# A change to a kernel

A Trainium2 kernel in raw Bass for eight cores. Each change is traced through the code before it is run; then its result is given, and at the end why.

## The inputs

From the reference program:

~~~python
kernel_name = 'mk_vit_tower_d1_tok_img768_r4_cf57db'
~~~

The reference program's inputs, by name, type and shape, before any split over the cores:

~~~text
x: float32 [32, 96, 96, 3]
L0_tok_W: float32 [768, 192]
L0_tok_b: float32 [192]
L0_tok_emb_table: float32 [38, 192]
L0_attn_w_qkv: float32 [576, 192]
L0_attn_w_proj: float32 [192, 192]
L0_attn_b_proj: float32 [192]
L0_ffn_ln1_g: float32 [192]
L0_ffn_ln1_b: float32 [192]
L0_ffn_in_proj_w: float32 [576, 192]
L0_ffn_in_proj_b: float32 [576]
L0_ffn_out_proj_w: float32 [192, 192]
L0_ffn_out_proj_b: float32 [192]
L0_ffn_ln2_g: float32 [192]
L0_ffn_ln2_b: float32 [192]
L0_ffn_router_w: float32 [8, 192]
L0_ffn_router_b: float32 [8]
L0_ffn_w1: float32 [8, 192, 768]
L0_ffn_b1: float32 [8, 768]
L0_ffn_w2: float32 [8, 768, 192]
L0_ffn_b2: float32 [8, 192]
~~~

## The kernel

This version passes the check below. Parts that the changes do not touch are left out, as marked.

~~~python
from contextlib import ExitStack
import numpy as np
import concourse.bass as bass
from concourse import mybir
F32 = mybir.dt.float32
ALU = mybir.AluOpType
ACT = mybir.ActivationFunctionType
AX = mybir.AxisListType
CORES, IMAGES, GRID, PATCH, D = 8, 32, 6, 16, 192
OWN = IMAGES // CORES
OTHERS = IMAGES - OWN
NPATCH = GRID * GRID
TOK = NPATCH + 1
S = TOK + 1
# ... lines 15 to 18 left out
KB = D // 2
OT = 2
PER = OWN // OT
OR = PER * S
XT = 8
XR = OTHERS * NPATCH // XT
# ... lines 25 to 30 stand in the diff
NU = H // HU
NG = NU // 2
R = HU * S
UW = 64
# ... lines 35 to 40 stand in the diff
SHIFT = 13.0 / ALPHA / BETA
STEP = 0.25 * ALPHA * BETA
GROUPS = 4
E, DFF = 8, 768
FC = DFF // 128
EU = E * FC
RING = 12
H_BANKS = 6
# ... lines 49 to 60 stand in the diff
BIG = 3.0e38
CHUNK_TILES = 2
CHUNK_IMAGES = CHUNK_TILES * XR // NPATCH
CHUNKS = [(0, OWN, 0, OT)] + [(OWN + i * CHUNK_IMAGES, CHUNK_IMAGES, OT + i * CHUNK_TILES, CHUNK_TILES)
# ... lines 65 to 69 left out
HALF_ROWS = [slice(0, 64), slice(64, 128)]
# ... lines 71 to 86 left out
C_HEAD = C_W + 1
# ... lines 88 to 92 left out
def build(nc, pat_own, pat_oth, w_tok, pos, b_tok, consts, wqk1, wv1, wproj1, bproj1, wqk2, bq2, bk2, wv2, bv2,
          wproj2, bproj2, affine, affine2, router, b_router, w1, w2, b1, b2, pick, out):
    with ExitStack() as ctx:
        embedding = ExitStack()
        scoring = ExitStack()
        def sb(name, shape, stack=ctx):
            return stack.enter_context(nc.sbuf_tensor(f"{name}_sb", shape, F32))
        def sem(name):
            return ctx.enter_context(nc.semaphore(name))
        def sems(name, n):
            return [sem(f"{name}{i}") for i in range(n)]
# ... lines 104 to 109 left out
        embedding.close()
        X = [sb(f"x_{s}", [128, NP, S]) for s in range(OWN)]
        V = [sb(f"v_{s}", [128, NP, S]) for s in range(OWN)]
# ... lines 113 to 120 stand in the diff
        kt = sb("kt", [128, NG, KEY_IMAGES, HALVES, S], scoring)
        xt = sb("xt", [KB, 2, COLS], scoring)
        ex = sb("ex", [R, UNITS, S], scoring)
        scoring_end = nc.sbuf_base
        scoring.close()
        w2t = sb("w2t", [128, E, FC * D])
        nt = sb("nt", [KB, OT, NG, OR])
# ... lines 128 to 131 left out
        xd = sb("xd", [OR, OT, KC, 2, 64])
        hacc = sb("hacc", [OR, OT, D])
        stat2 = sb("stat2", [OR, OT, 6])
        mv2 = sb("mv2", [OR, OT, 2])
        ve2, veu = sb("ve2", [OR, OT]), sb("veu", [OR, OT])
        rs2, rsu = sb("rs2", [OR, OT]), sb("rsu", [OR, OT])
# ... lines 138 to 146 stand in the diff
        top2 = sb("top2", [OR, OT, 8])
        lrep = sb("lrep", [OR, OT, 2 * E])
        chosen = sb("chosen", [OR, OT, E])
        pe8 = sb("pe8", [OR, OT, E])
        psel = sb("psel", [OR, OT, E])
        psum1 = sb("psum1", [OR, OT])
        pinv1 = sb("pinv1", [OR, OT])
        cmb = sb("cmb", [OR, OT, E])
        yt = sb("yt", [128, KC, OWN_COLS])
        outs = sb("outs", [OR, OT, D])
# ... lines 157 to 165 left out
        wcol = cst[0:R, C_W:C_W + 1]
        sel = [cst[0:R, C_SEL + SUM_ROWS - (b + 1) * HU:C_SEL + 2 * SUM_ROWS - (b + 1) * HU] for b in range(len(BATCHES))]
        head = [cst[:, C_HEAD + h:C_HEAD + h + 1] for h in range(HU)]
        minus_half = cst[:, C_HALF:C_HALF + 1]
# ... lines 170 to 183 stand in the diff
        br = sb("br", [OR, E])
        b1t = sb("b1t", [128, E, FC])
        b2t = sb("b2t", [128, D])
        pickt = sb("pickt", [128, E, 128])
# ... lines 188 to 207 left out
        ps = ctx.enter_context(nc.psum_tensor("ps", [128, 8, 512], F32))
        bank = [ps[:, i, :] for i in range(8)]
# ... lines 210 to 215 left out
        chain_bank = [bank[0:4], bank[4:8]]
# ... lines 217 to 219 left out
        spread_bank = [bank[2], bank[5], bank[6]]
        h_bank, y_bank, out_bank = [bank[i] for i in (0, 1, 3, 4, 2, 5)], bank[7], [bank[4], bank[0]]
# ... lines 222 to 225 left out
        out_done = sem("out_done")
        idle_ready = sem("idle_ready")
        pos_ready, zeroed, zeroed2, cls_done = sems("pos_ready", 2), sem("zeroed"), sem("zeroed2"), sem("cls_done")
        dve_step = sem("dve_step")
        var2_done, veps2_done, rstd2_done = sems("var2_done", OT), sems("veps2_done", OT), sems("rstd2_done", OT)
        vepsu_done, rstdu_done = sems("vepsu_done", OT), sems("rstdu_done", OT)
        var_done, veps_done, rstd_done = sem("var_done"), sem("veps_done"), sem("rstd_done")
        emb_ps, h_done, xn_done, xt_ps, xt_sb = sem("emb_ps"), sem("h_done"), sem("xn_done"), sem("xt_ps"), sem("xt_sb")
        qk_ps, qk_sb = sem("qk_ps"), sem("qk_sb")
        sc_ps, sub_done, exp_done, rz_done, en_done, cs_ps = (sem("sc_ps"), sem("sub_done"), sem("exp_done"), sem("rz_done"),
                                                              sem("en_done"), sem("cs_ps"))
        an_done, at_ps, at_sb, gram_ps, gram_sb = sem("an_done"), sem("at_ps"), sem("at_sb"), sem("gram_ps"), sem("gram_sb")
        v_ps, v_sb, u_ps, u_sb = sem("v_ps"), sem("v_sb"), sem("u_ps"), sem("u_sb")
        diag_done, spread_ps, cinv_done = sem("diag_done"), sem("spread_ps"), sem("cinv_done")
        x_done, half_ps, r_done, vw_done = (sems("x_done", OWN), sems("half_ps", OWN), sems("r_done", OWN),
                                            sems("vw_done", OWN))
        zeroed3 = sem("zeroed3")
        bias_ps, bias_sb = sem("bias_ps"), sem("bias_sb")
        nt_ps, nt_sb, proj_ps = sem("nt_ps"), sem("nt_sb"), sem("proj_ps")
        hown_b, h2_done, u_done, ub_done, xn2_done = sem("hown_b"), sem("h2_done"), sem("u_done"), sem("ub_done"), sem("xn2_done")
        x2_ps, x2_sb, qk2_ps, qk2_sb0, qk2_sb1 = sem("x2_ps"), sem("x2_sb"), sem("qk2_ps"), sem("qk2_sb0"), sem("qk2_sb1")
        v2_ps, v2_sb = sems("v2_ps", OT), sem("v2_sb")
        sc2_ps, sub2_done, exp2_done, an2_done = sem("sc2_ps"), sem("sub2_done"), sem("exp2_done"), sem("an2_done")
        at2_ps, at2_sb, ot_ps, ot_sb, mix_ps = (sem("at2_ps"), sem("at2_sb"), sem("ot_ps"),
                                                          sem("ot_sb"), sem("mix_ps"))
        xp_done, xm_n, xm_ps, xm_sb, router_ps, lsh_done, pe8_done = (sem("xp_done"), sem("xm_n"), sem("xm_ps"), sem("xm_sb"),
                                                                      sem("router_ps"), sem("lsh_done"), sem("pe8_done"))
# ... lines 253 to 262 stand in the diff
        class Steps:
            def __init__(self, eng, sem_):
                self.eng, self.sem, self.n = eng, sem_, 0
            def done(self, ins):
                self.n += 1
# ... lines 268 to 273 stand in the diff
            return ap.unsqueeze(2).to_broadcast([ap.shape[0], ap.shape[1], n])
        def pairs(b):
            return b[0:HP, 0:NP * S].rearrange("p (a n) -> p a n", n=S)
        def images_of(t):
            return range(t * PER, (t + 1) * PER)
        def unit_view(b, n, w=S):
            return b[0:R, 0:n * w].rearrange("p (a n) -> p a n", n=w)
# ... lines 281 to 287 left out
        LAG = 1
        SEQUENCE = []
        for k in range(2 * ITERS + LAG):
# ... lines 291 to 303 stand in the diff
                    chain(t, k)
        def run_experts(units, down, chain):
# ... lines 306 to 313 stand in the diff
                down(BLOCKS[-1])
        def run(order, steps):
            for step in order:
                steps[step[0]](int(step[1:]))
        @block.sync
        def _(sp):
            for piece in range(PIECES):
                ks = slice(piece * PC // PIECES, (piece + 1) * PC // PIECES)
                sp.dma_start(wtok[:, ks, :], w_tok[:, ks, :]).then_inc(tok_in[piece], 16)
                sp.dma_start(pt_own[:, 0, ks, :], pat_own[:, 0, ks, :]).then_inc(tok_in[piece], 16)
            sp.dma_start(pt_own[:, 1, :, :], pat_own[:, 1, :, :]).then_inc(patches_in[1], 16)
            sp.dma_start(posb[:, 0, :], pos[:, 0, :]).then_inc(pos_in[0], 16)
            sp.dma_start(btok[:, 0, :], b_tok[:, 0, :]).then_inc(pos_in[0], 16)
            for t in range(XT):
                sp.dma_start(pt_oth[:, t, :, :], pat_oth[t]).then_inc(patches_in[OT + t], 16)
                if t == 0:
                    sp.dma_start(cst[:, :], consts).then_inc(consts_in, 16)
                    sp.dma_start(posb[:, 1:3, :], pos[:, 1:3, :]).then_inc(pos_in[1], 16)
                    sp.dma_start(btok[:, 1:3, :], b_tok[:, 1:3, :]).then_inc(pos_in[1], 16)
                if t == 1:
                    for k, (lo, hi) in enumerate([(0, KB), (KB, D)]):
                        sp.dma_start(wqk[0][k][:, :, :], wqk1[lo:hi, :, :]).then_inc(qk1_in, 16)
            for k, (lo, hi) in enumerate([(0, KB), (KB, D)]):
                sp.dma_start(wv[0][k][:, :], wv1[lo:hi, :]).then_inc(attn1_in, 16)
            sp.dma_start(wproj[0][:, :, :], wproj1).then_inc(attn1_in, 16)
            sp.dma_start(bproj[0][:, :], bproj1).then_inc(attn1_in, 16)
            for k, (lo, hi) in enumerate([(0, KB), (KB, D)]):
                sp.dma_start(wqk[1][k][:, :, :], wqk2[lo:hi, :, :]).then_inc(attn2_in, 16)
                sp.dma_start(wv[1][k][:, :], wv2[lo:hi, :]).then_inc(attn2_in, 16)
            for dst, src in ((bq[:, :, :], bq2), (bk[:, :], bk2), (bv[:, :, :], bv2), (wproj[1][:, :, :], wproj2),
                             (bproj[1][:, :], bproj2), (aff[:, :], affine)):
                sp.dma_start(dst, src).then_inc(attn2_in, 16)
            for dst, src in ((aff2[:, :], affine2), (wr[:, :, :], router), (br[:, :], b_router),
                             (b1t[:, :, :], b1), (b2t[:, :], b2), (pickt[:, :, :], pick)):
                sp.dma_start(dst, src).then_inc(moe_in, 16)
            for e in range(E):
                sp.dma_start(w1t[:, e, :, :, :], w1[e]).then_inc(w1_in, 16)
            sp.wait_ge(cs_ps, len(BATCHES))
            for e in range(E):
                if e == 0:
                    for s in range(OWN):
                        sp.wait_ge(x_done[s], ITERS + 1)
                elif e % 2 == 0:
                    sp.wait_ge((h2_done, x2_ps, sc2_ps)[e // 2 - 1], OT)
# ... lines 358 to 365 stand in the diff
            mm = nc.tensor.matmul
            def tr(dst, src, n):
                return nc.tensor.transpose(dst, src, ident[0:n, 0:n])
            def keep_busy(free_bank, n):
                for _ in range(n):
                    mm(free_bank[:, 0:128], idle[:, 0:128], idle[:, 0:128], start=True, stop=True)
# ... lines 372 to 376 left out
            def embed(i):
# ... lines 378 to 382 left out
                for k in range(PC):
                    if i == 0 and k % (PC // PIECES) == 0:
                        pe.wait_ge(tok_in[k // (PC // PIECES)], 32)
                    src = pt_own[:, i, k, :] if i < OT else pt_oth[:, i - OT, k, :]
# ... lines 387 to 397 left out
            def qk(chunk):
# ... lines 399 to 404 left out
                for g in range(NG):
                    if chunk >= 1:
                        pe.wait_ge(qk_sb, (chunk - 1) * QK_PIECES + (g + 1) * GROUP_PIECES)
                    for kind in range(2):
                        dst = qk_bank[g][:, kind * width:(kind + 1) * width]
# ... lines 410 to 441 left out
            def own_v(half):
# ... lines 443 to 445 left out
                for i in range(PER):
                    s = half * PER + i
                    dst = qk_bank[half][0:S, i * D:(i + 1) * D]
                    tok = slice(s * S, (s + 1) * S)
# ... lines 450 to 452 left out
            def own_gram(s):
# ... lines 454 to 461 left out
                for h in range(H):
                    p, rows = h // 2, slice(h % 2 * 64, h % 2 * 64 + S)
                    last = mm(emb_bank[s % 2][rows, p * S:(p + 1) * S], at[:, s, h, :], at[:, s, h, :], start=True, stop=True)
                last.then_inc(gram_ps, 1)
            def own_u(i):
# ... lines 467 to 469 left out
                for h in range(H):
                    p, rows = h // 2, slice(h % 2 * 64, h % 2 * 64 + S)
# ... lines 472 to 484 left out
            def half_step(s, k):
                n = k // 2
                if k % 2 == 0:
                    pe.wait_ge(x_done[s], n + 1)
                    left, right = X[s], X[s]
                else:
                    pe.wait_ge(vw_done[s], 2 * (n + 1))
                    left, right = V[s], W[s]
                for h in range(H):
                    p, half, rows = h // 2, HALF_ROWS[h % 2], slice(h % 2 * 64, h % 2 * 64 + S)
# ... lines 495 to 509 stand in the diff
                C = chain_bank[t]
                tok = slice(t * OR, (t + 1) * OR)
                images = range(t * PER, (t + 1) * PER)
# ... lines 513 to 520 stand in the diff
                    for s in images:
                        pe.wait_ge(x_done[s], ITERS + 1)
                    for s in images:
                        for p in range(NP):
                            g, j = p // 3, p % 3
                            c = g * OR + s % PER * S
                            last = mm(C[0][j * 32:(j + 1) * 32, c:c + S], ubd[0:64 + S, s, p, :], X[s][0:64 + S, p, :], start=True, stop=True)
                    last.then_inc(nt_ps, 1)
                if k == 1:
                    pe.wait_ge(nt_sb, t + 1)
                    project(nt, 0, t, C[1][0:OR, 0:D]).then_inc(proj_ps, 1)
                if k == 3:
                    pe.wait_ge(xn2_done, t + 1)
                    features(t, C[0]).then_inc(x2_ps, 1)
                if k == 4:
# ... lines 536 to 538 left out
                    for g in range(NG):
                        if t == g == 0:
                            pe.wait_ge(bias_sb, 1)
                        for kind in range(2):
                            dst = C[2 + g][:, kind * OR:(kind + 1) * OR]
# ... lines 544 to 546 left out
                if k == 5:
                    for g, ready in enumerate((qk2_sb0, qk2_sb1)):
                        pe.wait_ge(ready, (HALVES + HU) * (t + 1))
# ... lines 550 to 559 left out
                if k == 6:
                    for s in images:
                        pe.wait_ge(an2_done, s + 1)
                        for i in range(NU):
                            last = tr(at2_bank(t, s)[0:TOK, i * R:(i + 1) * R], an[:, s, i, 0:TOK], R)
                        last.then_inc(at2_ps, 1)
# ... lines 566 to 582 stand in the diff
                    for c in range(KC):
                        last = tr(C[1][:, c * OR:(c + 1) * OR], xd[:, t, c, :, :].rearrange("p i n -> p (i n)"), OR)
                    last.then_inc(xm_ps, 1)
                if k == 10:
                    pe.wait_ge(xm_sb, KC * (t + 1))
# ... lines 588 to 603 stand in the diff
                for j in range(units.start, units.stop, 2):
                    e, f = j // FC, j % FC
                    if j == 0:
                        pe.wait_ge(w1_in, 16 * E)
                    if j == FIRST_BLOCK + 4:
                        pe.wait_ge(cb_sb0, 1)
                        pe.wait_ge(cb_sb1, 1)
                    elif j >= 4:
# ... lines 612 to 618 stand in the diff
            def down(units):
# ... lines 620 to 633 stand in the diff
            def inverse(t, k):
                for s in images_of(t):
                    half_step(s, k)
                if t == 0 and k < 2:
                    own_u(2 + k)
            def busy_chain(t, k):
                keep_busy(bank[3], FILL.get((t, k), 0))
                chain(t, k)
# ... lines 642 to 648 stand in the diff
                last.then_inc(yo_ps, 1)
        @block.scalar
        def _(act):
            def copy(dst, src, scale=1.0):
                return nc.scalar.activation(dst, src, ACT.Copy, scale=scale)
            def turned(i):
                act.wait_ge(xt_ps, i + 1)
                m = TILE_ROWS[i]
                copy(xt[:, :, cols(i)], tr_bank[0:KB, 0:256].rearrange("p (k n) -> p k n", k=2)[:, :, 0:m]).then_inc(xt_sb, 1)
            def qk(chunk):
# ... lines 659 to 666 left out
                for g in range(NG):
                    act.wait_ge(qk_ps, chunk * NG + g + 1)
                    keys, queries = [qk_bank[g][:, i * width:(i + 1) * width].rearrange("p (b n) -> p b n", b=n) for i in range(2)]
                    for half, rows in enumerate(HALF_ROWS):
                        place = key_image(first)
                        copy(kt[rows, g, place:place + n, half, toks[0]:toks[1]], keys[rows]).then_inc(qk_sb, 1)
                    for h in range(HU):
                        copy(qm[:, g, first:first + n, h, toks[0]:toks[1]], queries, head[h]).then_inc(qk_sb, 1)
# ... lines 675 to 686 left out
            def inverse(t, k):
# ... lines 688 to 698 left out
            def chain(t, k):
                C = chain_bank[t]
                tok = slice(t * OR, (t + 1) * OR)
                images = slice(t * PER, (t + 1) * PER)
                if k == 0:
                    act.wait_ge(nt_ps, t + 1)
                    copy(nt[:, t, :, :], C[0][0:KB, 0:NG * OR].rearrange("p (g n) -> p g n", g=NG)).then_inc(nt_sb, 1)
# ... lines 706 to 711 left out
                if k == 4:
# ... lines 713 to 719 left out
                    for h in range(HU):
                        nc.scalar.activation(qm2[:, 0, images, h, :], queries, ACT.Identity, bias=bq[:, 0, h:h + 1], scale=head[h])\
                            .then_inc(qk2_sb0, 1)
                if k == 5:
                    act.wait_ge(sub2_done, t + 1)
# ... lines 725 to 750 stand in the diff
                        spread_copy(copy, i).then_inc(cb_sb0, 1)
            def gelu(units):
                for j in units:
                    e, f = j // FC, j % FC
# ... lines 755 to 774 stand in the diff
            st = Steps(dve, dve_step)
            def front(i):
                m = TILE_ROWS[i]
# ... lines 778 to 784 left out
                VE.tensor_tensor(h, emb_bank[i % 2][0:m, 0:D], posb[0:m, pattern, :], ALU.add).then_inc(h_done, 1)
# ... lines 786 to 789 left out
            def back(i):
# ... lines 791 to 795 left out
                VE.tensor_scalar(xn[0:m, p, :], h, mv[0:m, p, 0:1], rstd[0:m, p:p + 1], ALU.subtract, ALU.mult).then_inc(xn_done, 1)
            def shift(b):
                n, u0 = BATCH_UNITS[b], UNIT0[b]
                src = unit_view(sc_bank[b % 2], n)
# ... lines 800 to 827 left out
            def own_u(i):
# ... lines 829 to 832 left out
                for h in range(2):
                    rows = slice(h * 64, h * 64 + S)
# ... lines 835 to 858 left out
            def inverse(t, k):
# ... lines 860 to 882 left out
            def chain(t, k):
                C = chain_bank[t]
                tok = slice(t * OR, (t + 1) * OR)
                images = slice(t * PER, (t + 1) * PER)
# ... lines 887 to 897 left out
                if k == 4:
# ... lines 899 to 903 left out
                    for half, rows in enumerate(HALF_ROWS):
                        VE.tensor_scalar(kt2[rows, 1, images, half, :], keys[rows], bk[rows, 1:2], None, ALU.add).then_inc(qk2_sb1, 1)
# ... lines 906 to 908 left out
                if k == 5:
                    dve.wait_ge(sc2_ps, t + 1)
                    src = pair_bank[t][0:R, :, 0:GROUPS * S].rearrange("p b (u n) -> p b u n", n=S)[:, :, :, 0:TOK]
# ... lines 912 to 914 left out
                    VE.tensor_tensor(ex2[:, t, :, :].rearrange("p (b u) n -> p b u n", b=2), src,
                                    most.unsqueeze(3).to_broadcast([R, 2, GROUPS, TOK]), ALU.subtract).then_inc(sub2_done, 1)
                if k == 6:
# ... lines 918 to 920 left out
                    st.done(VE.reciprocal(rz2[:, t, :], zs2[:, t, :]))
                    st.wait()
                    exps = ex2[:, t, :, :].rearrange("p (g s k) n -> p s g k n", g=NG, k=HALVES)
                    scale = rz2[:, t, :].rearrange("p (g s k) -> p s g k", g=NG, k=HALVES)
                    for i in range(PER):
# ... lines 926 to 939 stand in the diff
                    VE.tensor_tensor(xp[:, t, :], ub[:, t, :], C[0][0:OR, 0:D], ALU.add).then_inc(xp_done, 1)
                    moments(t, xp[:, t, :], xp_done, t + 1)
                if k == 9:
                    once = xp[:, t, :].rearrange("p (c n) -> p c n", c=KC)
                    normalize(t, xd[:, t, :, :, :], once.unsqueeze(2).to_broadcast([OR, KC, 2, 64]), rs2, rstd2_done[t], 2, xm_n)
# ... lines 945 to 970 stand in the diff
            def weigh(units):
                if units.start == 0:
                    dve.wait_ge(cb_sb0, 2)
                    dve.wait_ge(cb_sb1, 1)
                for j in units:
                    dve.wait_ge(gelu_done, j + 1)
                    VE.tensor_tensor(ht[:, j % RING, :], ht[:, j % RING, :], cb[:, j // FC, :], ALU.mult).then_inc(hc_done, 1)
            run_sequence(inverse, chain)
# ... lines 979 to 984 stand in the diff
                VE.tensor_tensor(outs[:, t, :], hacc[:, t, :], out_bank[t][0:OR, 0:D], ALU.add).then_inc(outs_done, 1)
        @block.gpsimd
        def _(pool):
            G = nc.gpsimd
            def inv_sqrt(dst, ve, var, nth, var_done, veps_done, rstd_done, factor=None, eps=EPS):
                pool.wait_ge(var_done, nth)
                if factor:
                    G.tensor_scalar(ve, var, factor, eps, ALU.mult, ALU.add).then_inc(veps_done, 1)
                else:
                    G.tensor_scalar(ve, var, eps, None, ALU.add).then_inc(veps_done, 1)
                pool.wait_ge(veps_done, nth)
                G.tensor_tensor(dst, ve, minus_half[0:dst.shape[0], :], ALU.pow).then_inc(rstd_done, 1)
            def tile(i):
                m, p = TILE_ROWS[i], i % 2
                inv_sqrt(rstd[0:m, p:p + 1], veps[0:m, p:p + 1], mv[0:m, p, 1:2], i + 1, var_done, veps_done, rstd_done)
            def softmax(b):
                us = slice(UNIT0[b], UNIT0[b] + BATCH_UNITS[b])
                pool.wait_ge(rz_done, b + 1)
                G.tensor_tensor(ex[:, us, :], ex[:, us, :], wide(rz[:, us], S), ALU.mult).then_inc(en_done, 1)
            def class_token(_):
                pool.wait_ge(qk_sb, QK_PIECES)
                for g in range(NG):
                    G.tensor_copy(qm[:, g, OWN:, :, 0], qm[:, g, 0, :, 0].unsqueeze(1).to_broadcast([128, OTHERS, HU]))\
                        .then_inc(cls_done, 1)
                    G.tensor_copy(kt[:, g, OWN:, :, 0], kt[:, g, 0, :, 0].unsqueeze(1).to_broadcast([128, KEY_IMAGES - OWN, HALVES])).then_inc(cls_done, 1)
# ... lines 1010 to 1012 left out
            G.memset(ubd[:, :, :, :], 0.0).then_inc(zeroed3, 1)
            G.memset(cmbt[:, :], 0.0).then_inc(cmbt_zero, 1)
            pool.wait_ge(pos_in[0], 32)
            G.tensor_tensor(posb[:, 0, :], posb[:, 0, :], btok[:, 0, :], ALU.add).then_inc(pos_ready[0], 1)
# ... lines 1017 to 1020 left out
            G.tensor_tensor(posb[:, 1:3, :], posb[:, 1:3, :], btok[:, 1:3, :], ALU.add).then_inc(pos_ready[1], 1)
            run(POOL_ORDER, {"R": tile, "C": class_token, "N": softmax})
            pool.wait_ge(attn1_in, ATTN1_IN)
            for t in range(OT):
                pool.wait_ge(xn_done, t + 1)
                G.tensor_tensor(hown[:, t, :], hown[:, t, :], bproj[0][:, :], ALU.add).then_inc(hown_b, 1)
            def inverse(t, k):
# ... lines 1028 to 1032 left out
            def chain(t, k):
                if k == 1:
                    inv_sqrt(rs2[:, t:t + 1], ve2[:, t:t + 1], mv2[:, t, 1:2], 1, var2_done[t], veps2_done[t], rstd2_done[t],
                             1 + EPS, EPS * EPS)
                    inv_sqrt(rsu[:, t:t + 1], veu[:, t:t + 1], mv2[:, t, 1:2], 1, var2_done[t], vepsu_done[t], rstdu_done[t])
# ... lines 1038 to 1049 stand in the diff
def kernel(**inputs):
    import concourse.bacc as bacc
    from concourse.bass_utils import run_bass_kernel_spmd
    a = {k: np.asarray(v) for k, v in inputs.items()}
    f = np.float32
    x = a["x"].reshape(IMAGES, GRID, PATCH, GRID, PATCH, 3).transpose(0, 1, 3, 2, 4, 5).reshape(IMAGES, NPATCH, PD)
# ... lines 1056 to 1071 left out
    for half in range(2):
        consts[half * 64:half * 64 + S, C_SHIFT:C_SHIFT + S] = SHIFT * np.eye(S, dtype=f)
    for h in range(HU):
        rows = slice(h * S, (h + 1) * S)
# ... lines 1076 to 1078 left out
        for half in range(2):
# ... lines 1080 to 1082 left out
    UF = HU * DH
    def qk_columns(w):
        o = np.zeros((w.shape[1], 2 * NG, 128), f)
        for g in range(NG):
            for kind in range(2):
                for half in range(2):
                    r0 = (1 - kind) * D + (2 * g + half) * UF
                    o[:, 2 * g + kind, half * 64:half * 64 + UF] = w[r0:r0 + UF].T
        return o
    def qk_layout(w):
        return qk_columns(w)
    def v_dense(w):
# ... lines 1095 to 1108 stand in the diff
    bq2 = np.zeros((128, NG, HU), f)
    for g in range(NG):
        for h in range(HU):
# ... lines 1112 to 1120 stand in the diff
        for k in range(2):
            affine[:, 2 * k + n] = v1[k * KB:(k + 1) * KB]
        for c in range(KC):
            affine2[:, 2 * c + n] = np.tile(v2[c * 64:(c + 1) * 64], 2)
    b2 = np.zeros((128, D), f)
    b2[0:E] = a["L0_ffn_b2"]
    w1 = a["L0_ffn_w1"].reshape(E, KC, 64, FC // 2, 2, 128).transpose(0, 4, 2, 3, 1, 5).reshape(E, 128, FC // 2, KC, 128)
    shared = {
# ... lines 1129 to 1137 stand in the diff
    }
    shared = {k: np.ascontiguousarray(v) for k, v in shared.items()}
    in_maps = []
    for c in range(CORES):
        imgs = core_images(c)
        own = np.zeros((OWN, S, PD), f)
# ... lines 1144 to 1155 left out
~~~

## The check

Each version is built for the chip and then run in the instruction-level simulator with its race detector on. The run must end, and the outputs must be finite and agree with the reference within bounds. A version can fail by a data race, a semaphore race, a deadlock, NaN or inf, wrong values, a read of memory that it has not written, or a refusal by the build. The simulator fills memory that was never written with NaN and refuses most reads of bytes that still belong to an earlier tile.

## Change 1, to the kernel above

~~~diff
--- before.py
+++ after.py
@@ -25,6 +25,8 @@
 TILES = OT + XT
 TILE_ROWS = [OR] * OT + [XR] * XT
 OWN_COLS = OWN * S
+TR = PER * TOK
+MC = OWN * TOK
 COLS = OWN_COLS + OTHERS * NPATCH
 H, DH = 12, 16
 HU = 3
@@ -35,6 +37,7 @@
 UNITS = IMAGES * NU
 ITERS = 6
 NP = H // 2
+HG = H // 4
 HP = 128
 ALPHA = float(min(np.roots([1.0, 7.0, 15.0, 13.0]).real))
 BETA = 7.0 + ALPHA
@@ -49,12 +52,13 @@
 FIRST_BLOCK = 8
 BLOCKS = [range(0, FIRST_BLOCK)] + [range(j, min(j + H_BANKS, EU)) for j in range(FIRST_BLOCK, EU, H_BANKS)]
 KC = D // 64
+OUT_ROWS = [slice(0, 32), slice(32, TOK)]
 def hidden_bank(j):
     return j % 4 if j < FIRST_BLOCK else (j - FIRST_BLOCK) % H_BANKS
 SPREAD = 3
 WARM_UP = 7
-FILL = {(0, 3): 11, (0, 9): 8, (0, 11): 8}
-LATE = [(1, 11), (1, 12)]
+FILL = {(0, 3): 11, (0, 9): 8}
+LATE = [(0, 11), (1, 11), (1, 12)]
 EPS = 1e-5
 SCALE = DH ** -0.5
 ROOT = float(np.float32(np.sqrt(PADS)))
@@ -113,8 +117,8 @@
         W = [sb(f"w_{s}", [128, NP, S]) for s in range(OWN)]
         gall = [sb(f"gall_{s}", [128, NP, S]) for s in range(OWN)]
         at = sb("at", [S, OWN, H, S])
-        ht = sb("ht", [128, RING, OWN_COLS])
-        cb = sb("cb", [128, E, OWN_COLS])
+        ht = sb("ht", [128, RING, MC])
+        cb = sb("cb", [128, E, MC])
         if nc.sbuf_base < embedding_end:
             sb("embedding_rest", [128, (embedding_end - nc.sbuf_base) // 4])
         qm = sb("qm", [128, NG, IMAGES, HU, S], scoring)
@@ -138,9 +142,9 @@
         xn2 = sb("xn2", [OR, OT, D])
         x2 = [sb("x2a", [KB, OWN_COLS]), sb("x2b", [KB, OWN_COLS])]
         qm2 = sb("qm2", [128, NG, OWN, HU, S])
-        v2 = sb("v2", [S, OWN, NU * UW])
-        ot = sb("ot", [128, OT, NG, OR])
-        xm = sb("xm", [128, KC, OWN_COLS])
+        v2 = sb("v2", [S, OWN, D + DH])
+        ot = sb("ot", [128, OT, HG, OR])
+        xm = sb("xm", [128, KC, MC])
         lg = sb("lg", [OR, OT, 2 * E])
         lsh = sb("lsh", [OR, OT, E])
         top8 = sb("top8", [OR, OT, 8])
@@ -170,14 +174,14 @@
         stack = cst[:, C_STACK:C_STACK + 64]
         ones = cst[:, C_ONE:C_ONE + 128]
         w1t = sb("w1t", [128, E, FC // 2, KC, 128])
-        cmbt = sb("cmbt", [128, OWN_COLS])
+        cmbt = sb("cmbt", [128, MC])
         wqk = [[sb(f"wqk{l}{k}", [KB, 2 * NG, 128]) for k in range(2)] for l in range(2)]
-        wv = [[sb(f"wv{l}{k}", [KB, (D, NU * UW)[l]]) for k in range(2)] for l in range(2)]
-        wproj = [sb(f"wproj{l}", [(KB, 128)[l], NG, D]) for l in range(2)]
+        wv = [[sb(f"wv{l}{k}", [KB, D]) for k in range(2)] for l in range(2)]
+        wproj = [sb(f"wproj{l}", [(KB, 128)[l], (NG, HG)[l], D]) for l in range(2)]
         bproj = [sb(f"bproj{l}", [OR, D]) for l in range(2)]
         bq = sb("bq", [128, NG, HU])
         bk = sb("bk", [128, NG])
-        bv = sb("bv", [128, NG, OR])
+        bv = sb("bv", [128, HG, OR])
         aff = sb("aff", [KB, 4])
         aff2 = sb("aff2", [128, 2 * KC])
         wr = sb("wr", [64, KC, E])
@@ -253,10 +257,10 @@
         cmb_done, cmbt_ps, cmbt_sb, cb_ps, cb_sb0, cb_sb1 = (sem("cmb_done"), sem("cmbt_ps"), sem("cmbt_sb"), sem("cb_ps"),
                                                              sem("cb_sb0"), sem("cb_sb1"))
         h_ps, gelu_done, hc_done, down_done, yt_sb, yo_ps, outs_done = (
-            sem("h_ps"), sem("gelu_done"), sem("hc_done"), sem("down_done"), sem("yt_sb"), sem("yo_ps"),
+            sem("h_ps"), sem("gelu_done"), sem("hc_done"), sem("down_done"), sems("yt_sb", OT), sem("yo_ps"),
             sem("outs_done"))
         hacc_done = sem("hacc_done")
-        cmbt_zero, warm_done = sem("cmbt_zero"), sem("warm_done")
+        cmbt_zero, warm_done, v2_end, yt_zero = sem("cmbt_zero"), sem("warm_done"), sem("v2_end"), sem("yt_zero")
         block = ctx.enter_context(nc.Block())
         GROUP_PIECES = HALVES + HU
         QK_PIECES = NG * GROUP_PIECES
@@ -268,6 +272,10 @@
                 ins.then_inc(self.sem, 1)
             def wait(self):
                 self.eng.wait_ge(self.sem, self.n)
+        def tokens(ap):
+            return ap.rearrange("p (s n) -> p s n", n=S)[:, :, 0:TOK]
+        def token_cols(t):
+            return slice(t * TR, (t + 1) * TR)
         def cols(i):
             return slice(i * OR, (i + 1) * OR) if i < OT else slice(OWN_COLS + (i - OT) * XR, OWN_COLS + (i - OT + 1) * XR)
         def wide(ap, n):
@@ -291,13 +299,15 @@
             SEQUENCE += [("I", t, k - t * LAG) for t in range(OT) if 0 <= k - t * LAG < 2 * ITERS]
         for k in range(11):
             SEQUENCE += [("C", 0, k), ("C", 1, k)]
-        SEQUENCE += [("C", 0, 11)]
         def spread_copy(copy, i):
             n = min(SPREAD, E - i * SPREAD)
             return copy(cb[:, i * SPREAD:i * SPREAD + n, :],
-                        spread_bank[i][:, 0:n * OWN_COLS].rearrange("p (e n) -> p e n", e=n))
-        def run_sequence(inverse, chain, last=len(SEQUENCE)):
-            for kind, t, k in SEQUENCE[0:last]:
+                        spread_bank[i][:, 0:n * MC].rearrange("p (e n) -> p e n", e=n))
+        def out_features(copy, t):
+            return copy(yt[:, :, t * OR:(t + 1) * OR].rearrange("p c (s n) -> p c s n", n=S)[:, :, :, 0:TOK],
+                        y_bank[:, 0:KC * MC].rearrange("p (c s n) -> p c s n", c=KC, n=TOK)[:, :, t * PER:(t + 1) * PER, :])
+        def run_sequence(inverse, chain):
+            for kind, t, k in SEQUENCE:
                 if kind == "I":
                     inverse(t, k)
                 else:
@@ -306,8 +316,8 @@
             for n, block_units in enumerate(BLOCKS):
                 units(block_units)
                 if n == 0:
-                    chain(1, 11)
-                    chain(1, 12)
+                    for t, k in LATE:
+                        chain(t, k)
                 elif down:
                     down(BLOCKS[n - 1])
             if down:
@@ -358,8 +368,9 @@
                 sp.dma_start(w2t[:, e, :], w2[e]).then_inc(w2_in, 16)
             for t in range(OT):
                 sp.wait_ge(outs_done, t + 1)
-                sp.dma_start(out[t * PER, :, :], outs[0:TOK, t, :]).then_inc(out_done, 16)
-            sp.wait_ge(out_done, 16 * OWN)
+                for rows in OUT_ROWS:
+                    sp.dma_start(out[t * PER, rows, :], outs[rows, t, :]).then_inc(out_done, 16)
+            sp.wait_ge(out_done, 16 * OWN * len(OUT_ROWS))
         QK1_IN, ATTN1_IN, ATTN2_IN, MOE_IN = 16 * 2, 16 * 4, 16 * 10, 16 * 6
         @block.tensor
         def _(pe):
@@ -495,15 +506,16 @@
                     last = mm(inv_bank[s][rows, p * S:(p + 1) * S], left[half, p, :], right[half, p, :], start=True, stop=True)
                 last.then_inc(half_ps[s], 1)
             def project(src, l, t, dst):
-                for g in range(NG):
-                    last = mm(dst, src[:, t, g, :], wproj[l][:, g, :], start=(g == 0), stop=(g == NG - 1))
+                n = (NG, HG)[l]
+                for g in range(n):
+                    last = mm(dst, src[:, t, g, :], wproj[l][:, g, :], start=(g == 0), stop=(g == n - 1))
                 return last
             def features(t, dst):
                 tr(dst[0:KB, 0:OR], xn2[:, t, 0:KB], OR)
                 return tr(dst[0:KB, OR:2 * OR], xn2[:, t, KB:D], OR)
             def values2(t, i):
                 tok = slice((t * PER + i) * S, (t * PER + i + 1) * S)
-                dst = chain_bank[t][1][0:S, i * 256:(i + 1) * 256]
+                dst = chain_bank[t][1][0:S, i * D:(i + 1) * D]
                 mm(dst, x2[0][:, tok], wv[1][0][:, :], start=True, stop=False)
                 mm(dst, x2[1][:, tok], wv[1][1][:, :], start=False, stop=True).then_inc(v2_ps[t], 1)
             def chain(t, k):
@@ -513,8 +525,8 @@
                 if k == 0 and t == 0:
                     pe.wait_ge(u_sb, 2 * OWN)
                     pe.wait_ge(attn2_in, ATTN2_IN)
-                    for g in range(NG):
-                        last = mm(bank[2][0:OR, 0:D], bv[:, g, :], wproj[1][:, g, :], start=(g == 0), stop=(g == NG - 1))
+                    for g in range(HG):
+                        last = mm(bank[2][0:OR, 0:D], bv[:, g, :], wproj[1][:, g, :], start=(g == 0), stop=(g == HG - 1))
                     last.then_inc(bias_ps, 1)
                 if k == 0:
                     pe.wait_ge(u_sb, 2 * OWN)
@@ -566,17 +578,16 @@
                 if k == 7:
                     pe.wait_ge(v2_sb, t + 1)
                     pe.wait_ge(at2_sb, PER * (t + 1))
-                    for g in range(NG):
-                        for s in images:
-                            for half in range(2):
-                                i = 2 * g + half
-                                c = (g * PER + s % PER) * R
-                                last = mm(C[2][half * 64:half * 64 + 64, c:c + R],
-                                          v2[0:TOK, s, i * UW:(i + 1) * UW],
-                                          at[0:TOK, s, i * HU:(i + 1) * HU, :].rearrange("p h n -> p (h n)"), start=True, stop=True)
+                    if t == 0:
+                        pe.wait_ge(v2_end, 1)
+                    for s in images:
+                        for h in range(H):
+                            c = h // 4 * OR + s % PER * S
+                            last = mm(C[2][h % 4 * 32:(h % 4 + 1) * 32, c:c + S], v2[0:TOK, s, h * DH:h * DH + 32], at[0:TOK, s, h, :],
+                                      start=True, stop=True)
                     last.then_inc(ot_ps, 1)
                 if k == 8:
-                    pe.wait_ge(ot_sb, HU * (t + 1))
+                    pe.wait_ge(ot_sb, t + 1)
                     project(ot, 1, t, C[0][0:OR, 0:D]).then_inc(mix_ps, 1)
                 if k == 9:
                     pe.wait_ge(xm_n, t + 1)
@@ -588,16 +599,16 @@
                     if t == 0:
                         pe.wait_ge(moe_in, MOE_IN)
                     for c in range(KC):
-                        last = mm(C[2][0:OR, 0:E], xm[0:64, c, tok], wr[:, c, :], start=(c == 0), stop=(c == KC - 1))
+                        last = mm(C[2][0:TR, 0:E], xm[0:64, c, token_cols(t)], wr[:, c, :], start=(c == 0), stop=(c == KC - 1))
                     last.then_inc(router_ps, 1)
                 if k == 11:
                     pe.wait_ge(cmb_done, t + 1)
-                    tr(C[2][0:E, 0:OR], cmb[:, t, :], OR).then_inc(cmbt_ps, 1)
+                    tr(C[2][0:E, 0:TR], cmb[0:TR, t, :], TR).then_inc(cmbt_ps, 1)
                 if k == 12:
                     pe.wait_ge(cmbt_sb, OT)
                     for e in range(E):
-                        i = e % SPREAD * OWN_COLS
-                        last = mm(spread_bank[e // SPREAD][:, i:i + OWN_COLS], pickt[:, e, :], cmbt[:, :], start=True, stop=True)
+                        i = e % SPREAD * MC
+                        last = mm(spread_bank[e // SPREAD][:, i:i + MC], pickt[:, e, :], cmbt[:, :], start=True, stop=True)
                         if e % SPREAD == SPREAD - 1 or e == E - 1:
                             last.then_inc(cb_ps, 1)
             def hidden(units):
@@ -612,7 +623,7 @@
                         pe.wait_ge(gelu_done, j + 2 - (4 if j < FIRST_BLOCK + 4 else H_BANKS))
                     for c in range(KC):
                         for i, rows in enumerate(HALF_ROWS):
-                            last = mm(h_bank[hidden_bank(j + i)][:, 0:OWN_COLS], w1t[rows, e, f // 2, c, :], xm[rows, c, :],
+                            last = mm(h_bank[hidden_bank(j + i)][:, 0:MC], w1t[rows, e, f // 2, c, :], xm[rows, c, :],
                                       start=(c == 0), stop=(c == KC - 1))
                             if c == KC - 1:
                                 last.then_inc(h_ps, 1)
@@ -620,14 +631,14 @@
                 if units.start == 0:
                     pe.wait_ge(w2_in, 16 * E)
                     for c in range(KC):
-                        mm(y_bank[0:64, c * OWN_COLS:(c + 1) * OWN_COLS], b2t[:, c * 64:(c + 1) * 64], cmbt[:, :],
+                        mm(y_bank[0:64, c * MC:(c + 1) * MC], b2t[:, c * 64:(c + 1) * 64], cmbt[:, :],
                            start=(c == 0), stop=False)
                 for j in range(units.start, units.stop, 2):
                     pe.wait_ge(hc_done, j + 2)
                     for c in range(KC):
                         for i, rows in enumerate(HALF_ROWS):
                             e, f = (j + i) // FC, (j + i) % FC
-                            last = mm(y_bank[rows, c * OWN_COLS:(c + 1) * OWN_COLS], w2t[:, e, f * D + c * 64:f * D + (c + 1) * 64],
+                            last = mm(y_bank[rows, c * MC:(c + 1) * MC], w2t[:, e, f * D + c * 64:f * D + (c + 1) * 64],
                                       ht[:, (j + i) % RING, :], start=(j == 0 and i == 1 and c == 0), stop=(j + 2 == EU and c == KC - 1))
                             if c == KC - 1:
                                 last.then_inc(down_done, 1)
@@ -642,7 +653,7 @@
             run_sequence(inverse, busy_chain)
             run_experts(hidden, down, busy_chain)
             for t in range(OT):
-                pe.wait_ge(yt_sb, t + 1)
+                pe.wait_ge(yt_sb[t], 1)
                 tok = slice(t * OR, (t + 1) * OR)
                 for c in range(KC):
                     last = mm(out_bank[t][0:OR, c * 64:(c + 1) * 64], yt[:, c, tok], stack, start=True, stop=True)
@@ -725,26 +736,30 @@
                     nc.scalar.activation(ex2[:, t, :, :], ex2[:, t, :, :], ACT.Exp, scale=SCALE).then_inc(exp2_done, 1)
                 if k == 6:
                     act.wait_ge(v2_ps[t], PER)
-                    copy(v2[:, images, :], C[1][0:S, :].rearrange("p (s n) -> p s n", s=PER)).then_inc(v2_sb, 1)
+                    copy(v2[:, images, 0:D], C[1][0:S, 0:PER * D].rearrange("p (s n) -> p s n", s=PER)).then_inc(v2_sb, 1)
                     for i in range(PER):
                         act.wait_ge(at2_ps, PER * t + i + 1)
                         copy(at[0:TOK, t * PER + i, :, :], at2_bank(t, i)[0:TOK, 0:H * S].rearrange("p (h n) -> p h n", n=S))\
                             .then_inc(at2_sb, 1)
+                if k == 7:
+                    act.wait_ge(ot_ps, t + 1)
+                    copy(ot[:, t, :, :], C[2][:, 0:HG * OR].rearrange("p (g n) -> p g n", g=HG)).then_inc(ot_sb, 1)
                 if k == 9:
                     act.wait_ge(xm_ps, t + 1)
                     if t == 0:
                         act.wait_ge(moe_in, MOE_IN)
                     for c in range(KC):
-                        nc.scalar.activation(xm[:, c, tok], C[1][:, c * OR:(c + 1) * OR], ACT.Identity,
+                        nc.scalar.activation(xm[:, c, token_cols(t)].rearrange("p (s n) -> p s n", n=TOK),
+                                             tokens(C[1][:, c * OR:(c + 1) * OR]), ACT.Identity,
                                              bias=aff2[:, 2 * c + 1:2 * c + 2], scale=aff2[:, 2 * c:2 * c + 1]).then_inc(xm_sb, 1)
                 if k == 10:
                     act.wait_ge(lsh_done, t + 1)
-                    nc.scalar.activation(pe8[:, t, :], lsh[:, t, :], ACT.Exp).then_inc(pe8_done, 1)
+                    nc.scalar.activation(pe8[0:TR, t, :], lsh[0:TR, t, :], ACT.Exp).then_inc(pe8_done, 1)
                 if k == 11:
                     act.wait_ge(cmbt_ps, t + 1)
                     if t == 0:
                         act.wait_ge(cmbt_zero, 1)
-                    copy(cmbt[0:E, tok], C[2][0:E, 0:OR]).then_inc(cmbt_sb, 1)
+                    copy(cmbt[0:E, token_cols(t)], C[2][0:E, 0:TR]).then_inc(cmbt_sb, 1)
                 if k == 12:
                     for i in range(0, -(-E // SPREAD), 2):
                         act.wait_ge(cb_ps, i + 1)
@@ -755,20 +770,19 @@
                     act.wait_ge(h_ps, j + 1)
                     if j >= RING:
                         act.wait_ge(down_done, j - RING + 1)
-                    nc.scalar.activation(ht[:, j % RING, :], h_bank[hidden_bank(j)][:, 0:OWN_COLS], ACT.Gelu, bias=b1t[:, e, f:f + 1])\
+                    nc.scalar.activation(ht[:, j % RING, :], h_bank[hidden_bank(j)][:, 0:MC], ACT.Gelu, bias=b1t[:, e, f:f + 1])\
                         .then_inc(gelu_done, 1)
-            run_sequence(inverse, chain, len(SEQUENCE) - 1)
+            run_sequence(inverse, chain)
             nc.scalar.activation(warm[:, :], idle[0:1, 0:1], ACT.Gelu).then_inc(warm_done, 1)
             act.wait_ge(warm_done, 1)
-            chain(0, 11)
             run_experts(gelu, None, chain)
             act.wait_ge(down_done, EU)
-            for t in range(OT):
-                tok = slice(t * OR, (t + 1) * OR)
-                copy(yt[:, :, tok], y_bank[:, 0:KC * OWN_COLS].rearrange("p (c n) -> p c n", c=KC)[:, :, tok]).then_inc(yt_sb, 1)
+            act.wait_ge(yt_zero, 1)
+            out_features(copy, 0).then_inc(yt_sb[0], 1)
             for t in range(OT):
                 act.wait_ge(outs_done, t + 1)
-                nc.scalar.dma_start(out[t * PER + 1, :, :], outs[S:S + TOK, t, :]).then_inc(out_done, 16)
+                for rows in OUT_ROWS:
+                    nc.scalar.dma_start(out[t * PER + 1, rows, :], outs[S + rows.start:S + rows.stop, t, :]).then_inc(out_done, 16)
         @block.vector
         def _(dve):
             VE = nc.vector
@@ -926,14 +940,6 @@
                         dst = an[:, t * PER + i, :, 0:TOK].rearrange("p (g k) n -> p g k n", g=NG)
                         VE.tensor_tensor(dst, exps[:, i], scale[:, i].unsqueeze(3).to_broadcast([R, NG, HALVES, TOK]), ALU.mult)\
                             .then_inc(an2_done, 1)
-                if k == 7:
-                    dve.wait_ge(ot_ps, t + 1)
-                    src = C[2][:, 0:NG * PER * R].rearrange("p (s h n) -> p s h n", h=HU, n=S)
-                    dst = ot[:, t, :, :].rearrange("p g (s n) -> p (g s) n", n=S)
-                    VE.tensor_scalar(dst, src[:, :, 0, :], head[0], None, ALU.mult).then_inc(ot_sb, 1)
-                    for h in range(1, HU):
-                        dve.wait_ge(ot_sb, HU * t + h)
-                        VE.scalar_tensor_tensor(dst, src[:, :, h, :], head[h], dst, ALU.mult, ALU.add).then_inc(ot_sb, 1)
                 if k == 8:
                     dve.wait_ge(ub_done, t + 1)
                     dve.wait_ge(mix_ps, t + 1)
@@ -945,26 +951,26 @@
                 if k == 10:
                     dve.wait_ge(moe_in, MOE_IN)
                     dve.wait_ge(router_ps, t + 1)
-                    st.done(VE.tensor_tensor(lg[:, t, 0:E], C[2][0:OR, 0:E], br[:, :], ALU.add))
+                    st.done(VE.tensor_tensor(lg[0:TR, t, 0:E], C[2][0:TR, 0:E], br[0:TR, :], ALU.add))
                     st.wait()
-                    st.done(VE.max(top8[:, t, :], lg[:, t, 0:E]))
+                    st.done(VE.max(top8[0:TR, t, :], lg[0:TR, t, 0:E]))
                     st.wait()
-                    VE.tensor_scalar(lsh[:, t, :], lg[:, t, 0:E], top8[:, t, 0:1], None, ALU.subtract).then_inc(lsh_done, 1)
-                    st.done(VE.tensor_copy(top2[:, t, 0:2], top8[:, t, 0:2]))
+                    VE.tensor_scalar(lsh[0:TR, t, :], lg[0:TR, t, 0:E], top8[0:TR, t, 0:1], None, ALU.subtract).then_inc(lsh_done, 1)
+                    st.done(VE.tensor_copy(top2[0:TR, t, 0:2], top8[0:TR, t, 0:2]))
                     st.wait()
-                    st.done(VE.match_replace(lrep[:, t, :], top2[:, t, :], lg[:, t, :], BIG))
+                    st.done(VE.match_replace(lrep[0:TR, t, :], top2[0:TR, t, :], lg[0:TR, t, :], BIG))
                     st.wait()
-                    st.done(VE.tensor_tensor(chosen[:, t, :], lrep[:, t, 0:E], lg[:, t, 0:E], ALU.not_equal))
+                    st.done(VE.tensor_tensor(chosen[0:TR, t, :], lrep[0:TR, t, 0:E], lg[0:TR, t, 0:E], ALU.not_equal))
                 if k == 11:
                     dve.wait_ge(pe8_done, t + 1)
                     st.wait()
-                    st.done(VE.tensor_tensor(psel[:, t, :], pe8[:, t, :], chosen[:, t, :], ALU.mult))
+                    st.done(VE.tensor_tensor(psel[0:TR, t, :], pe8[0:TR, t, :], chosen[0:TR, t, :], ALU.mult))
                     st.wait()
-                    st.done(VE.tensor_reduce(psum1[:, t:t + 1], psel[:, t, :], axis=AX.X, op=ALU.add))
+                    st.done(VE.tensor_reduce(psum1[0:TR, t:t + 1], psel[0:TR, t, :], axis=AX.X, op=ALU.add))
                     st.wait()
-                    st.done(VE.reciprocal(pinv1[:, t:t + 1], psum1[:, t:t + 1]))
+                    st.done(VE.reciprocal(pinv1[0:TR, t:t + 1], psum1[0:TR, t:t + 1]))
                     st.wait()
-                    VE.tensor_scalar(cmb[:, t, :], psel[:, t, :], pinv1[:, t:t + 1], None, ALU.mult).then_inc(cmb_done, 1)
+                    VE.tensor_scalar(cmb[0:TR, t, :], psel[0:TR, t, :], pinv1[0:TR, t:t + 1], None, ALU.mult).then_inc(cmb_done, 1)
                 if k == 12:
                     dve.wait_ge(cb_ps, 2)
                     spread_copy(VE.tensor_copy, 1).then_inc(cb_sb1, 1)
@@ -979,6 +985,9 @@
             for t, k in LATE:
                 chain(t, k)
             run_experts(weigh, None, lambda t, k: None)
+            dve.wait_ge(down_done, EU)
+            dve.wait_ge(yt_zero, 1)
+            out_features(VE.tensor_copy, 1).then_inc(yt_sb[1], 1)
             for t in range(OT):
                 dve.wait_ge(hacc_done, t + 1)
                 dve.wait_ge(yo_ps, t + 1)
@@ -1038,12 +1047,16 @@
                 if k == 8:
                     inv_sqrt(rs2[:, t:t + 1], ve2[:, t:t + 1], mv2[:, t, 1:2], 2, var2_done[t], veps2_done[t], rstd2_done[t])
                 if k == 2:
+                    if t == 0:
+                        G.memset(v2[:, :, D:D + DH], 0.0).then_inc(v2_end, 1)
                     pool.wait_ge(bias_sb, 1)
                     pool.wait_ge(u_done, t + 1)
                     G.tensor_tensor(ub[:, t, :], u[:, t, :], bproj[1][:, :], ALU.add).then_inc(ub_done, 1)
                 if k == 8:
                     pool.wait_ge(xp_done, t + 1)
                     G.tensor_tensor(hacc[:, t, :], h2[:, t, :], xp[:, t, :], ALU.add).then_inc(hacc_done, 1)
+                    if t == OT - 1:
+                        G.memset(yt[:, :, :].rearrange("p c (s n) -> p c s n", n=S)[:, :, :, S - 1], 0.0).then_inc(yt_zero, 1)
             run_sequence(inverse, chain)
 def core_images(c):
     return [(c * OWN + i) % IMAGES for i in range(IMAGES)]
@@ -1095,14 +1108,10 @@
         return w[2 * D:].T
     def proj_dense(w):
         return w.T.reshape(NG, KB, D).transpose(1, 0, 2)
-    def v_layout(w):
-        o = np.zeros((w.shape[1], NU, UW), f)
-        o[:, :, 0:UF] = w[2 * D:].T.reshape(w.shape[1], NU, UF)
-        return o.reshape(w.shape[1], NU * UW)
-    def proj_layout(w):
-        o = np.zeros((2, 64, NG, D), f)
-        o[:, 0:UF] = w.T.reshape(NG, 2, UF, D).transpose(1, 2, 0, 3)
-        return o.reshape(128, NG, D)
+    def by_head(rows):
+        o = np.zeros((4, 32, HG, rows.shape[1]), f)
+        o[:, 0:DH] = rows.reshape(HG, 4, DH, rows.shape[1]).transpose(1, 2, 0, 3)
+        return o.reshape(128, HG, rows.shape[1])
     wq, wi, bi = a["L0_attn_w_qkv"], a["L0_ffn_in_proj_w"], a["L0_ffn_in_proj_b"]
     b2d = qk_layout(bi.reshape(3 * D, 1))[0]
     bk2 = np.stack([b2d[2 * g] for g in range(NG)], axis=1)
@@ -1112,9 +1121,6 @@
             for half in range(2):
                 rows = slice(half * 64 + h * DH, half * 64 + (h + 1) * DH)
                 bq2[rows, g, h] = b2d[2 * g + 1][rows]
-    bv2 = np.zeros((2, 64, NG), f)
-    bv2[:, 0:UF] = bi[2 * D:].reshape(NG, 2, UF).transpose(1, 2, 0)
-    bv2 = bv2.reshape(128, NG)
     affine, affine2 = np.zeros((KB, 4), f), np.zeros((128, 2 * KC), f)
     for n, name in enumerate(("g", "b")):
         v1, v2 = a["L0_ffn_ln1_" + name], a["L0_ffn_ln2_" + name]
@@ -1129,9 +1135,9 @@
         "w_tok": a["L0_tok_W"].reshape(PC, 128, D).transpose(1, 0, 2), "pos": pos, "b_tok": b_tok, "consts": consts,
         "wqk1": qk_layout(wq), "wv1": v_dense(wq), "wproj1": proj_dense(a["L0_attn_w_proj"]),
         "bproj1": np.tile(a["L0_attn_b_proj"], (OR, 1)),
-        "wqk2": qk_layout(wi), "bq2": bq2, "bk2": bk2, "wv2": v_layout(wi),
-        "bv2": np.repeat(bv2[:, :, None], OR, axis=2),
-        "wproj2": proj_layout(a["L0_ffn_out_proj_w"]), "bproj2": np.tile(a["L0_ffn_out_proj_b"], (OR, 1)), "affine": affine,
+        "wqk2": qk_layout(wi), "bq2": bq2, "bk2": bk2, "wv2": v_dense(wi),
+        "bv2": by_head(np.tile(bi[2 * D:, None], (1, OR))),
+        "wproj2": by_head(a["L0_ffn_out_proj_w"].T), "bproj2": np.tile(a["L0_ffn_out_proj_b"], (OR, 1)), "affine": affine,
         "affine2": affine2, "router": a["L0_ffn_router_w"].T.reshape(KC, 64, E).transpose(1, 0, 2), "b_router": np.tile(a["L0_ffn_router_b"], (OR, 1)),
         "w1": w1, "w2": a["L0_ffn_w2"].reshape(E, FC, 128, D).transpose(0, 2, 1, 3).reshape(E, 128, FC * D),
         "b1": a["L0_ffn_b1"].reshape(E, FC, 128).transpose(2, 0, 1), "b2": b2, "pick": pick,
~~~

### Trace

1. Hunks in order.
 - Constants: TR=2*37=74, MC=4*37=148, HG=3. OUT_ROWS is added, FILL loses (0,11) and LATE gains it.
 - SBUF shapes: ht, cb, xm and cmbt shrink to 148 columns. v2 becomes [38,4,208], ot [128,2,3,76]. wv, wproj and bv change.
 - Semaphores: yt_sb becomes a pair; v2_end and yt_zero are new.
 - Helpers: tokens, token_cols, out_features; run_sequence loses `last`.
 - Output DMAs: split by rows.
 - PE: project, values2, bias, k=7, 8, 10, 11, 12, hidden, down, final.
 - ACT: v2 copy, new k=7, xm, pe8, cmbt, gelu, one yt copy.
 - DVE: k=7 removed, router on 74 rows, the other yt copy.
 - Pool: two memsets.
 - Host: by_head.

2. Does the per-head matmul stay inside v2 and read written bytes? `v2[0:TOK, s, h * DH:h * DH + 32]` gives h=0: 0..31, h=5: 80..111, h=11: 176..207 of 208. Columns 0..191 come from the ACT copy, waited through v2_sb. Columns 192..207 come from `G.memset(v2[:, :, D:D + DH], 0.0)`, waited through `pe.wait_ge(v2_end, 1)` at t=0. PE queue order carries that wait to t=1.

3. Can that memset land on live scoring data? Pool reaches k=2 after k=1, whose inv_sqrt waits on var2_done[0]. That statistic follows proj_ps, and so follows the whole inverse phase. The old tenants are finished.

4. Is the ot layout consistent? Head h goes to partitions h%4*32..+32 and column h//4*76 + s%2*38. Head 11, s=1 ends at 2*76+38+38=228=HG*OR. All four quadrants and all 228 columns are written before ACT copies them. `by_head` reshapes 192 rows to (3,4,16) and puts head 4g+q at partitions 32q..32q+15 of group g, leaving 16..31 zero. The extra 16 rows of ot hold the next head's finite values times zero weights. bv uses the same map.

5. Do the `start=True` flags destroy a sum? Every k=7 matmul is a single group, and the Trainium skill's PSUM page says that `first_mm` clears bits, not data. For values2, image 0 completes at columns 0..191 before image 1 starts at 192..383, so its data stays. ACT reads 0:384.

6. Is the removed DVE block's count replaced? ot_sb now rises once per t in ACT k=7, after `act.wait_ge(ot_ps, t + 1)`. PE k=8 waits t+1, giving 1 then 2. DVE k=8 still waits on mix_ps, so no order is lost. ACT k=7 for t=0 sits behind k=6 for t=1, whose at2_ps needs only PE k=6, issued before PE k=7. No cycle results.

7. Token packing: `xm[:, c, token_cols(t)]` is 74 columns viewed as (2,37), and tokens() of 76 PSUM columns is also (2,37). The router has 74 output rows, and each following DVE and ACT operand uses 0:74. The transpose takes cmb[0:74] into 8x74. token_cols(1)=74..147 fills cmbt, and rows 8..127 were zeroed under cmbt_zero.

8. Does moving (0,11) behind the first block collide or hang? Units 0..7 use banks 0,1,3,4, the two late transposes use banks 2 and 6, and k=12 uses 2,5,6. keep_busy on bank 3 no longer has a (0,11) entry. PE, ACT and DVE all run (0,11),(1,11),(1,12). ACT first finishes eight gelus, fed by hidden, without a need for hc_done; 8 is below RING=12. cmbt_sb reaches 2 before PE k=12. Spread width is 3*148=444 columns, within 512. Unit 12 still waits for both cb_sb0 and cb_sb1.

9. Output DMAs: rows 0..31 and 32..36 per image, on the second image from 38. SP issues 4, ACT issues 4, each adds 16, total 128 = 16*4*2. Only the full total is waited.

10. Space: resident constants change by wproj +192, bv +76, two wv -128, cmbt -4 floats, that is +544 bytes. v2, ht, cb and xm shrink. The total cannot be formed from the printed lines.

11. yt bytes: the memset of column 37 of each image is [128,3,4] elements, disjoint from the copies of 0..36. Both copiers wait for yt_zero, so PE's wait on yt_sb[t] covers the padding too. Source view: 444 columns = 3*4*37, with images 0..1 for t=0 and 2..3 for t=1. Shapes agree at [128,3,2,37].

12. Who reads y_bank now, and when? Before, ACT made both copies in queue order. Now ACT runs `act.wait_ge(down_done, EU)`, `act.wait_ge(yt_zero, 1)`, `out_features(copy, 0)`. DVE runs `dve.wait_ge(down_done, EU)`, `dve.wait_ge(yt_zero, 1)`, `out_features(VE.tensor_copy, 1)`. With EU=8*6=48, the same last down matmul releases both. yt_zero was raised long before.

13. Are the two reads kept apart by bank or quadrant? y_bank is bank[7] for both. Both span 128 partitions, so all four quadrants are shared; ACT takes columns 0..73 of each 148 and DVE 74..147. Disjoint columns do not help: the Trainium skill's PSUM page has a ScalarE read with a VectorE read on one bank and quadrant raising PSUM_COLLISION and mostly returning wrong data.

14. Does any semaphore order them? ACT increments yt_sb[0], which only PE waits on. DVE increments yt_sb[1], which only PE waits on. DVE's last weigh feeds the last down through hc_done, and both engines are then idle until that matmul ends. Nothing separates the reads. The two-engine splits at k=4 (g=0 on ACT, g=1 on DVE) and k=12 (banks 2 and 6 against bank 5) each keep to distinct banks; this new split does not.

15. Weighing: layout, counts, late order and padding close. The unordered pair on bank 7 remains and is released together on every schedule. The doubt is whether the detector counts two reads as a bank conflict, since the bytes read are never overwritten. The forecast is a PSUM bank conflict between ACT's and DVE's copies from y_bank.

Verdict before the run: it fails with a data race (chance of passing: 40 in 100).

### Result

The version failed with a data race.

~~~text
PsumBankConflict: PSUM bank conflict (core 0): DVE READ(ps) and the earlier Activation READ(ps) both use PSUM bank 7, partitions 0-31, and nothing orders them: the earlier instruction is Activation instruction #198 and engine DVE is only synchronized with Activation instructions through #197.
Prior Instruction I-2165 : ACT Activation wait:S[yt_zero]>=1 out=[dt.float32@yt_sb_set:[[456, 128], [152, 3], [38, 2], [1, 37]]] in=[dt.float32@ps_set+3584:[[4096, 128], [148, 3], [1, 74]], 0, 1, 0] func=ActivationFunctionType.Copy  update:S[yt_sb0]++1
Current Instruction I-2855 : DVE TensorCopy wait:S[yt_zero]>=1 out=[dt.float32@yt_sb_set+76:[[456, 128], [152, 3], [38, 2], [1, 37]]] in=[dt.float32@ps_set+3658:[[4096, 128], [148, 3], [1, 74]]]  update:S[yt_sb1]++1
~~~

## Trying a fix

Steps 13 and 14 found it: Activation #198 is `out_features(copy, 0)`, the DVE TensorCopy is `out_features(VE.tensor_copy, 1)`, and both read bank 7. DVE needs a wait on ACT's completion; `yt_sb[0]` already signals it.

~~~diff
--- before.py
+++ after.py
@@ -988,4 +988,5 @@
             dve.wait_ge(down_done, EU)
             dve.wait_ge(yt_zero, 1)
+            dve.wait_ge(yt_sb[0], 1)
             out_features(VE.tensor_copy, 1).then_inc(yt_sb[1], 1)
             for t in range(OT):
~~~

ACT raises `yt_sb[0]` when its copy ends, before it waits on `outs_done`, so DVE's read of bank 7 comes strictly later and no cycle forms. No count changes, and PE's wait for at least one on the same semaphore still holds. The conflict arose near the end, so only the last projections, additions and split output DMAs stay unseen; their banks and counts agree. Wrong values remain the smaller risk. Chance of passing: 90 in 100.

The patched version passed the check.

The pass confirms that DVE's wait for `yt_sb[0]`, raised when ACT's copy completes, orders the two reads of bank 7; the patched version was not run on a chip. It cures the fault with the one order that was missing. It gives up the overlap of the two copies and keeps the split over ACT and DVE, as well as the rest of the change. The printed lines show no other place to mend.

## Why change 1 failed

The rule comes from the message and from the PSUM page of the Trainium skill: two engines on one bank and quadrant need an order, even read against read and at disjoint columns. Before the change both copies stood in ACT's loop, so one FIFO engine made both reads. A chip could be harmed too if the two copies overlap in time; how far they do was not run.

The trace in hindsight. The forecast before the first run was right, and by the true cause. Steps 12 to 14 decided it and hold: one bank, all four quadrants shared, one common release, and no semaphore between the two copies.

Step 15's doubt, whether two reads count as a bank conflict, is settled by `DVE READ(ps)` against `Activation READ(ps)` in the message. Step 3 rested partly on left-out lines, the `moments` call behind `var2_done`. Step 14's k=4 split did so too. Step 10 could form no space total. The patched version keeps the packing, v2 padding, late order and split DMAs, so they passed in the simulator together.

To carry over. When a copy out of PSUM is split between ScalarE and VectorE, compare the banks and partition quadrants of the two sources, not their columns. If they share a quadrant of one bank, keep both reads on one engine or find a semaphore that orders the two reads; a common wait on the producer gives no order.
